# DLRM tower: embedding lookup, pairwise dot products and a three-layer MLP

A Trainium2 kernel in raw Bass, and a series of changes to it. Each change is traced through the code, then its result is given.

For 512 samples in four tiles of 128, the kernel looks up 26 embeddings, forms the dot products of all pairs of 27 vectors and runs three dense layers. Twelve fields are looked up on the tensor engine as one-hot matmuls over tables split into `hi` and `lo`; the other fourteen are fetched into `got` by indirect DMAs issued from Pool, transposed through `turn_ps` and copied into `vecs`. `gram` multiplies each sample's vectors into `gram_ps`, the vector and scalar engines lay the products out in `pairs`, and `turn_pairs` transposes them through `zt_ps` into `zt` for layer 1, the last tile's first third going through `turn_ps[0]` instead. Layers 1 and 2 of tiles 0 to 2 use the two `h1_ps` banks in turn, while the last tile uses `turn_ps`; `h2` is a view of `dist`, which the one-hot marks have finished with by then. Every handover between engines is a counting semaphore incremented by the producing instruction.

## The inputs

The reference program's inputs, by name, type and shape:

~~~text
r_dense_features: float32 [512, 128]
ids: int32 [512, 26]
tbl_0: float32 [125000, 128]
tbl_1: float32 [12500, 128]
tbl_2: float32 [1000, 128]
tbl_3: float32 [12500, 128]
tbl_4: float32 [1000, 128]
tbl_5: float32 [1250, 128]
tbl_6: float32 [1000, 128]
tbl_7: float32 [12500, 128]
tbl_8: float32 [1250, 128]
tbl_9: float32 [1250, 128]
tbl_10: float32 [12500, 128]
tbl_11: float32 [1250, 128]
tbl_12: float32 [1250, 128]
tbl_13: float32 [1000, 128]
tbl_14: float32 [1000, 128]
tbl_15: float32 [1250, 128]
tbl_16: float32 [1250, 128]
tbl_17: float32 [1000, 128]
tbl_18: float32 [1000, 128]
tbl_19: float32 [12500, 128]
tbl_20: float32 [1250, 128]
tbl_21: float32 [12500, 128]
tbl_22: float32 [12500, 128]
tbl_23: float32 [1000, 128]
tbl_24: float32 [1000, 128]
tbl_25: float32 [1250, 128]
W_top1: float32 [607, 512]
b_top1: float32 [512]
W_top2: float32 [512, 256]
b_top2: float32 [256]
W_top3: float32 [256, 1]
~~~

## The kernel

This version passes the check below.

~~~python
from contextlib import ExitStack
import numpy as np
import concourse.bass as bass
from concourse import mybir
F32 = mybir.dt.float32
F32R = mybir.dt.float32r
I32 = mybir.dt.int32
I16 = mybir.dt.int16
ALU = mybir.AluOpType
ACT = mybir.ActivationFunctionType
P = 128
BATCH, DIM, FIELDS = 512, 128, 26
TILES = BATCH // P
SLOTS = FIELDS + 1
HALF = (SLOTS - 1) // 2
ETS = SLOTS + 1
H1, H2 = 512, 256
ONEHOT = [2, 4, 6, 13, 14, 17, 18, 23, 24, 5, 8, 9]
CHUNKS = [8, 8, 8, 8, 8, 8, 8, 8, 8, 10, 10, 10]
NOH = len(ONEHOT)
CH_MAX = max(CHUNKS)
ROW_COLS = CH_MAX
GATHERED = [f for f in range(FIELDS) if f not in ONEHOT]
GROUP = [4, 4, 3, 3]
GROUPS = len(GROUP)
GROUP_AT = [sum(GROUP[:i]) for i in range(GROUPS + 1)]
DENSE_SLOT = 23
SET_SLOT = [0, 2, 4, 6, 8, 10]
GROUP_SLOT = [12, 16, 20, 24]
assert GROUP_AT[-1] == len(GATHERED) and SLOTS % 2 == 1
RAWS = 3
SETS = [[0, 1], [2, 3], [4, 5], [6, 7], [8, 9], [10, 11]]
SET_COUNT = len(SETS)
def unit_columns(u):
    n = [CHUNKS[j] for j in SETS[u // 2]]
    half, rest = min(n) // 2, (min(n) + max(n)) // 2
    cs = [*range(half), *range(min(n), rest)] if u % 2 == 0 else [*range(half, min(n)), *range(rest, max(n))]
    return [(c, s) for c in cs for s in range(len(n)) if c < n[s]]
UNITS = 2 * SET_COUNT
COLS = [unit_columns(u) for u in range(UNITS)]
COLS_MAX = max(len(q) for q in COLS)
MARKS = [[(c, [x for x, _ in q].index(c), [s for x, s in q if x == c][0], [x for x, _ in q].count(c))
          for c in sorted({x for x, _ in q})] for q in COLS]
TURN_BANKS = 3
PARTS = 8
ACT_MARKS = [0, 1, 1, 1, 1, 0, 1, 1, 1, 1, 1, 1]
ACT_AT = [3, 3, 3, 3, 3, 3, 3, 3, 3, 3, 4, 4]
def by_act(u, m):
    return ACT_AT[u] <= m < ACT_AT[u] + ACT_MARKS[u]
DVE_MARKS = [len(MARKS[u]) - ACT_MARKS[u] for u in range(UNITS)]
NEAR = SLOTS - HALF
ZCH = 3
ZF = SLOTS // ZCH
ZK = ZF * HALF
AHEAD = ZF + HALF
BLK = 32
QUADS = P // BLK
NT1, NT2 = H1 // P, H2 // P
def slot_fields():
    at = {DENSE_SLOT: 0}
    for slot, fields in zip(SET_SLOT, SETS):
        at.update({slot + s: 1 + ONEHOT[j] for s, j in enumerate(fields)})
    at.update({GROUP_SLOT[i] + k: 1 + GATHERED[GROUP_AT[i] + k] for i in range(GROUPS) for k in range(GROUP[i])})
    return [at[slot] for slot in range(SLOTS)]
def w1_pair_rows():
    of = slot_fields()
    rows = []
    for f in range(SLOTS):
        for step in range(1, HALF + 1):
            a, b = sorted((of[f], of[(f + step) % SLOTS]))
            if a == 0:
                rows.append(DIM + b - 1)
            else:
                i, j = a - 1, b - 1
                rows.append(DIM + FIELDS + i * FIELDS - i * (i + 1) // 2 + j - i - 1)
    return rows
def dlrm_tower(nc, ids, ids_oh, dense_t, oh_tables, tables, w1_pairs, w1_dense, w2, w3, b1, b2, ident, rows, out):
    ctx = ExitStack()
    with ctx:
        def sb(name, shape, dt=F32):
            return ctx.enter_context(nc.sbuf_tensor(name, shape, dt))
        def psum(name, shape):
            return ctx.enter_context(nc.psum_tensor(name, shape, F32))
        def sem(name):
            return ctx.enter_context(nc.semaphore(name))
        ids_sb = sb("ids_sb", [P, TILES * FIELDS], I32)
        ids_bc = sb("ids_bc", [P, NOH, BATCH], I16)
        ident_sb = sb("ident_sb", [P, P])
        rows_sb = sb("rows_sb", [P, 2 * ROW_COLS + 1])
        raw = sb("raw", [P, RAWS, COLS_MAX * DIM])
        hi = sb("hi", [P, 2, COLS_MAX * DIM], F32R)
        lo = sb("lo", [P, 2, COLS_MAX * DIM], F32R)
        onehot = sb("onehot", [P, 2, COLS_MAX * BATCH], F32R)
        dist = sb("dist", [P, 2 * BATCH])
        vecs = sb("vecs", [P, BATCH, ETS])
        dense = sb("dense", [P, BATCH])
        got = sb("got", [P, TILES, len(GATHERED), DIM])
        zfull = sb("zfull", [P, SLOTS + HALF, BLK])
        pairs = sb("pairs", [P, SLOTS, HALF])
        zt = sb("zt", [ZK, ZCH, P])
        w1p_sb = sb("w1p_sb", [ZK, ZCH, H1])
        w1d_sb = sb("w1d_sb", [P, 2, H1])
        w2_sb = sb("w2_sb", [P, NT1, H2])
        w3_sb = sb("w3_sb", [P, NT2])
        b1_sb = sb("b1_sb", [P, NT1])
        b2_sb = sb("b2_sb", [P, NT2])
        h1 = sb("h1", [P, 2, NT1, P])
        h2 = dist[:].rearrange("p (m b) -> p m b", m=NT2)
        y_sb = sb("y_sb", [P, TILES])
        turn_ps = [psum(f"turn_ps{i}", [P, 512]) for i in range(TURN_BANKS)]
        gram_banks = psum("gram_ps", [P, 2, 512])
        gram_ps = gram_banks[:].rearrange("p s (b g) -> p (s b) g", g=BLK)
        zt_ps = psum("zt_ps", [P, 512])
        h1_banks = psum("h1_ps", [P, 2, 512])
        h1_ps = [h1_banks[:, i, :] for i in range(2)]
        set_banks = [gram_banks, h1_banks]
        h1_at = [[h1_ps[t % 2][:, n * P:(n + 1) * P] for n in range(NT1)] for t in range(TILES - 1)]
        h2_at = [[h1_ps[t % 2][:, m * P:(m + 1) * P] for m in range(NT2)] for t in range(TILES - 1)]
        h1_at.append([turn_ps[1 + n // 2][:, n % 2 * P:(n % 2 + 1) * P] for n in range(NT1)])
        h2_at.append([turn_ps[1 + m][:, 0:P] for m in range(NT2)])
        y_ps = zt_ps[:, ZCH * P:ZCH * P + TILES]
        zt0_ps = turn_ps[0][0:ZK, 0:P]
        ids_in = sem("ids_in")
        rows_in = sem("rows_in")
        bc_in = [sem(f"bc_in{k}") for k in range(SET_COUNT)]
        table_in = [sem(f"table_in{u}") for u in range(UNITS)]
        table0_in = sem("table0_in")
        ident_in = sem("ident_in")
        dense_in = sem("dense_in")
        weights_in = sem("weights_in")
        dense_moved = sem("dense_moved")
        gathered = [[sem(f"gathered{t}_{i}") for i in range(GROUPS)] for t in range(TILES)]
        hi_ready = sem("hi_ready")
        lo_ready = sem("lo_ready")
        oh_dve = sem("oh_dve")
        dist_ready = sem("dist_ready")
        oh_act = sem("oh_act")
        looked_up = sem("looked_up")
        fixed_ready = sem("fixed_ready")
        turned = sem("turned")
        vecs_moved = sem("vecs_moved")
        gram_done = sem("gram_done")
        z_ready = sem("z_ready")
        near_ready = sem("near_ready")
        pairs_ready = sem("pairs_ready")
        zt_done = sem("zt_done")
        zt_ready = sem("zt_ready")
        zt0_ready = sem("zt0_ready")
        w1_summed = sem("w1_summed")
        h1_done = sem("h1_done")
        h1a_ready = sem("h1a_ready")
        h1b_ready = sem("h1b_ready")
        h2_done = sem("h2_done")
        h2_ready = sem("h2_ready")
        h2_far_ready = sem("h2_far_ready")
        y_done = sem("y_done")
        y_ready = sem("y_ready")
        out_done = sem("out_done")
        def walk(f0, f1):
            z = zfull[:]
            return bass.AP(z.tensor, z.offset + BLK + (BLK + 1) * f0, [z.ap[0], [BLK + 1, f1 - f0], [BLK, HALF]])
        def width(u):
            return len(COLS[u]) * DIM
        def dve_marks(u, m):
            return sum(DVE_MARKS[:u]) + sum(not by_act(u, i) for i in range(m))
        def act_marks(u, m):
            return sum(ACT_MARKS[:u]) + sum(by_act(u, i) for i in range(m))
        def mark_of(u, q):
            return [c for c, _, _, _ in MARKS[u]].index(COLS[u][q][0])
        def columns(u, m):
            c, q, s, n = MARKS[u][m]
            j = SETS[u // 2][s]
            there = onehot[:, u % 2, q * BATCH:(q + n) * BATCH].rearrange("p (n b) -> p n b", n=n)
            return there, ids_bc[:, j:j + n, :]
        block = ctx.enter_context(nc.Block())
        @block.sync
        def _(sp):
            half = width(0) // 2
            sp.dma_start(ids_sb[:], ids).then_inc(ids_in, 16)
            sp.dma_start(ids_bc[:, 0:len(SETS[0]), :], ids_oh[0:len(SETS[0])].rearrange("(o j) b -> o j b", o=1).to_broadcast(
                [P, len(SETS[0]), BATCH])).then_inc(bc_in[0], 16)
            sp.dma_start(raw[:, 0, 0:half], oh_tables[0][:, 0:half]).then_inc(table0_in, 16)
            sp.dma_start(raw[:, 0, half:width(0)], oh_tables[0][:, half:]).then_inc(table_in[0], 16)
            for u in range(1, UNITS):
                if u >= RAWS:
                    sp.wait_ge(lo_ready, u - RAWS + 1)
                sp.dma_start(raw[:, u % RAWS, 0:width(u)], oh_tables[u]).then_inc(table_in[u], 16)
                if u == 1:
                    sp.dma_start(ident_sb[:], ident).then_inc(ident_in, 16)
                if u % 2 == 1 and u < UNITS - 1:
                    k = u // 2 + 1
                    j, n = SETS[k][0], len(SETS[k])
                    sp.dma_start(ids_bc[:, j:j + n, :], ids_oh[j:j + n].rearrange("(o j) b -> o j b", o=1).to_broadcast(
                        [P, n, BATCH])).then_inc(bc_in[k], 16)
            sp.dma_start(dense[:], dense_t).then_inc(dense_in, 16)
            for there, here in ((w1p_sb, w1_pairs), (w1d_sb, w1_dense), (w2_sb, w2), (w3_sb, w3), (b1_sb, b1), (b2_sb, b2)):
                sp.dma_start(there[:], here).then_inc(weights_in, 16)
            sp.wait_ge(y_ready, 1)
            sp.dma_start(out, y_sb[:]).then_inc(out_done, 16)
            sp.wait_ge(out_done, 16)
        @block.gpsimd
        def _(pool):
            pool.wait_ge(ids_in, 16)
            for t in range(TILES):
                for i, k in ((i, k) for i in range(GROUPS) for k in range(GROUP_AT[i], GROUP_AT[i + 1])):
                    at = t * FIELDS + GATHERED[k]
                    nc.gpsimd.indirect_dma_start(
                        out=got[:, t, k, :], out_offset=None, in_=tables[k],
                        in_offset=bass.IndirectOffsetOnAxis(ap=ids_sb[:, at:at + 1], axis=0),
                    ).then_inc(gathered[t][i], 16)
        @block.scalar
        def _(act):
            half = width(0) // 2
            act.dma_start(rows_sb[:], rows).then_inc(rows_in, 16)
            def split(u):
                if u >= 2:
                    act.wait_ge(looked_up, u - 1)
                if u == 0:
                    act.wait_ge(table0_in, 16)
                    nc.scalar.activation(hi[:, 0, 0:half], raw[:, 0, 0:half], ACT.Copy).then_inc(hi_ready, 1)
                    act.wait_ge(table_in[0], 16)
                    nc.scalar.activation(hi[:, 0, half:width(0)], raw[:, 0, half:width(0)], ACT.Copy).then_inc(hi_ready, 1)
                else:
                    act.wait_ge(table_in[u], 16)
                    nc.scalar.activation(hi[:, u % 2, 0:width(u)], raw[:, u % RAWS, 0:width(u)], ACT.Copy).then_inc(hi_ready, 1)
            def mark(u):
                act.wait_ge(rows_in, 16)
                act.wait_ge(bc_in[u // 2], 16)
                for m in range(ACT_AT[u], ACT_AT[u] + ACT_MARKS[u]):
                    c, _, _, fields = MARKS[u][m]
                    there, row_numbers = columns(u, m)
                    far = dist[:, 0:fields * BATCH].rearrange("p (n b) -> p n b", n=fields)
                    n = act_marks(u, m)
                    if n > 0:
                        act.wait_ge(oh_act, n)
                    nc.scalar.activation(far, row_numbers, ACT.Square, bias=rows_sb[:, ROW_COLS + c:ROW_COLS + c + 1]
                                         ).then_inc(dist_ready, 1)
                    act.wait_ge(dist_ready, n + 1)
                    nc.scalar.activation(there, far, ACT.Relu, bias=rows_sb[:, 2 * ROW_COLS:], scale=-1.0
                                         ).then_inc(oh_act, 1)
            def move_looked_up(k, b0=0, b1=BATCH):
                act.wait_ge(looked_up, 2 * k + 2)
                at, n = SET_SLOT[k], len(SETS[k])
                nc.scalar.activation(vecs[:, b0:b1, at:at + n], set_banks[k % 2][:, 0:n, b0:b1].rearrange("d s b -> d b s"),
                                     ACT.Copy).then_inc(fixed_ready, 1)
            def move_group(t, i):
                act.wait_ge(turned, GROUPS * t + i + 1)
                nc.scalar.activation(
                    vecs[:, t * P:(t + 1) * P, GROUP_SLOT[i]:GROUP_SLOT[i] + GROUP[i]],
                    turn_ps[(GROUPS * t + i) % TURN_BANKS][:, 0:GROUP[i] * P].rearrange("d (s b) -> d b s", s=GROUP[i]),
                    ACT.Copy).then_inc(vecs_moved, 1)
            def relu_h1a(t):
                act.wait_ge(h1_done, 2 * t + 1)
                for n in range(NT1 // 2):
                    nc.scalar.activation(h1[:, t % 2, n, :], h1_at[t][n], ACT.Relu, bias=b1_sb[:, n:n + 1]).then_inc(h1a_ready, 1)
            def relu_h2(t, ms=range(NT2)):
                act.wait_ge(h2_done, NT2 * t + ms[-1] + 1)
                for m in ms:
                    nc.scalar.activation(h2[:, m, t * P:(t + 1) * P], h2_at[t][m], ACT.Relu, bias=b2_sb[:, m:m + 1]
                                         ).then_inc(h2_ready, 1)
            def near_pairs(t):
                act.wait_ge(z_ready, 2 * t + 1)
                if t > 0:
                    act.wait_ge(zt_done, t)
                nc.scalar.activation(pairs[:, 0:NEAR, :], walk(0, NEAR), ACT.Copy).then_inc(near_ready, 1)
            split(0)
            mark(0)
            split(1)
            mark(1)
            split(2)
            mark(2)
            move_looked_up(0)
            move_group(0, 0)
            split(3)
            mark(3)
            split(4)
            mark(4)
            move_looked_up(1)
            move_group(0, 1)
            split(5)
            mark(5)
            move_group(0, 2)
            split(6)
            mark(6)
            move_looked_up(2)
            move_group(0, 3)
            split(7)
            mark(7)
            split(8)
            mark(8)
            move_looked_up(3)
            move_group(1, 0)
            split(9)
            mark(9)
            move_group(1, 1)
            split(10)
            mark(10)
            move_looked_up(4)
            move_group(1, 2)
            split(11)
            mark(11)
            move_looked_up(5, 0, P)
            move_looked_up(5, P, BATCH)
            move_group(1, 3)
            act.wait_ge(weights_in, 6 * 16)
            move_group(2, 0)
            near_pairs(0)
            near_pairs(1)
            move_group(2, 1)
            relu_h2(0)
            move_group(2, 2)
            move_group(2, 3)
            relu_h2(1)
            move_group(3, 0)
            near_pairs(2)
            move_group(3, 1)
            move_group(3, 2)
            move_group(3, 3)
            act.wait_ge(z_ready, 2 * (TILES - 1) + 1)
            act.wait_ge(zt_done, TILES - 1)
            nc.scalar.activation(pairs[:, 0:ZF, :], walk(0, ZF), ACT.Copy).then_inc(near_ready, 1)
            act.wait_ge(z_ready, 2 * (TILES - 1) + 2)
            nc.scalar.activation(pairs[:, ZF:NEAR, :], walk(ZF, NEAR), ACT.Copy).then_inc(near_ready, 1)
            act.wait_ge(zt_done, TILES)
            nc.scalar.activation(zt[:, 0, :], zt0_ps, ACT.Copy).then_inc(zt0_ready, 1)
            relu_h2(2)
            relu_h1a(TILES - 1)
            relu_h2(TILES - 1, [0])
            act.wait_ge(y_done, 1)
            nc.scalar.activation(y_sb[:], y_ps, ACT.Copy).then_inc(y_ready, 1)
        @block.vector
        def _(dve):
            dve.wait_ge(rows_in, 16)
            for u in range(UNITS):
                if u % 2 == 0:
                    dve.wait_ge(bc_in[u // 2], 16)
                if u >= 2:
                    dve.wait_ge(looked_up, u - 1)
                for m, (c, _, _, _) in enumerate(MARKS[u]):
                    if by_act(u, m):
                        continue
                    there, row_numbers = columns(u, m)
                    nc.vector.tensor_scalar(there, row_numbers, rows_sb[:, c:c + 1], None, ALU.is_equal).then_inc(oh_dve, 1)
                dve.wait_ge(hi_ready, u + 2)
                nc.vector.tensor_tensor(lo[:, u % 2, 0:width(u)], raw[:, u % RAWS, 0:width(u)],
                                        hi[:, u % 2, 0:width(u)], ALU.subtract).then_inc(lo_ready, 1)
            dve.wait_ge(dense_in, 16)
            nc.vector.tensor_copy(vecs[:, :, DENSE_SLOT], dense[:]).then_inc(dense_moved, 1)
            dve.wait_ge(weights_in, 6 * 16)
            nc.vector.tensor_tensor(w1d_sb[:, 0, :], w1d_sb[:, 0, :], w1d_sb[:, 1, :], ALU.add).then_inc(w1_summed, 1)
            def pair_products(t):
                dve.wait_ge(gram_done, t + 1)
                if t > 0:
                    dve.wait_ge(near_ready, t)
                    dve.wait_ge(pairs_ready, t)
                nc.vector.transpose(zfull[:, 0:SLOTS, :], gram_ps[:, :, 0:SLOTS].rearrange("q b g -> q g b")
                                    ).then_inc(z_ready, 1)
                nc.vector.transpose(zfull[:, SLOTS:, :], gram_ps[:, :, 0:HALF].rearrange("q b g -> q g b")
                                    ).then_inc(z_ready, 1)
                dve.wait_ge(z_ready, 2 * t + 2)
                if t > 0:
                    dve.wait_ge(zt_done, t)
                nc.vector.tensor_copy(pairs[:, NEAR:, :], walk(NEAR, SLOTS)).then_inc(pairs_ready, 1)
            def zt_copy(t):
                dve.wait_ge(zt_done, t + 1)
                if t > 0:
                    dve.wait_ge(h1_done, 2 * t)
                nc.vector.tensor_copy(zt[:].rearrange("k c b -> k (c b)"), zt_ps[0:ZK, 0:ZCH * P]
                                      ).then_inc(zt_ready, 1)
            def relu_h1b(t, ns=range(NT1)):
                dve.wait_ge(h1_done, 2 * t + 2)
                for n in ns:
                    nc.vector.tensor_scalar(h1[:, t % 2, n, :], h1_at[t][n], b1_sb[:, n:n + 1], 0.0, ALU.add, ALU.max
                                            ).then_inc(h1b_ready, 1)
            def relu_h2_far(t):
                dve.wait_ge(h2_done, NT2 * t + 2)
                nc.vector.tensor_scalar(h2[:, 1, t * P:(t + 1) * P], h2_at[t][1], b2_sb[:, 1:2], 0.0, ALU.add, ALU.max
                                        ).then_inc(h2_far_ready, 1)
            pair_products(0)
            zt_copy(0)
            pair_products(1)
            relu_h1b(0)
            zt_copy(1)
            relu_h1b(1)
            pair_products(2)
            zt_copy(2)
            relu_h1b(2)
            dve.wait_ge(gram_done, TILES)
            dve.wait_ge(near_ready, TILES - 1)
            dve.wait_ge(pairs_ready, TILES - 1)
            for row, g0, g1 in ((0, 0, AHEAD), (AHEAD, AHEAD, SLOTS), (SLOTS, 0, HALF)):
                nc.vector.transpose(zfull[:, row:row + g1 - g0, :], gram_ps[:, :, g0:g1].rearrange("q b g -> q g b")
                                    ).then_inc(z_ready, 1)
            dve.wait_ge(z_ready, 2 * (TILES - 1) + 3)
            dve.wait_ge(zt_done, TILES - 1)
            nc.vector.tensor_copy(pairs[:, NEAR:, :], walk(NEAR, SLOTS)).then_inc(pairs_ready, 1)
            dve.wait_ge(zt_done, TILES + 1)
            dve.wait_ge(h1_done, 2 * (TILES - 1))
            nc.vector.tensor_copy(zt[:, 1:, :].rearrange("k c b -> k (c b)"), zt_ps[0:ZK, P:ZCH * P]).then_inc(zt_ready, 1)
            relu_h1b(TILES - 1, range(NT1 // 2, NT1))
            relu_h2_far(TILES - 1)
        @block.tensor
        def _(pe):
            def look_up(u):
                banks = set_banks[u // 2 % 2]
                if u >= 4 and u % 2 == 0:
                    pe.wait_ge(fixed_ready, u // 2 - 1)
                for q, (c, s) in enumerate(COLS[u]):
                    m = mark_of(u, q)
                    if by_act(u, m):
                        pe.wait_ge(oh_act, act_marks(u, m) + 1)
                    else:
                        pe.wait_ge(oh_dve, dve_marks(u, m) + 1)
                    if q == 0:
                        pe.wait_ge(hi_ready, u + 2 if u > 0 else 1)
                    if u == 0 and q == len(COLS[0]) // 2:
                        pe.wait_ge(hi_ready, 2)
                    nc.tensor.matmul(banks[:, s, :], hi[:, u % 2, q * DIM:(q + 1) * DIM],
                                     onehot[:, u % 2, q * BATCH:(q + 1) * BATCH], start=(c == 0), stop=False)
                pe.wait_ge(lo_ready, u + 1)
                for q, (c, s) in enumerate(COLS[u]):
                    last = nc.tensor.matmul(banks[:, s, :], lo[:, u % 2, q * DIM:(q + 1) * DIM],
                                            onehot[:, u % 2, q * BATCH:(q + 1) * BATCH], start=False,
                                            stop=(c == CHUNKS[SETS[u // 2][s]] - 1))
                last.then_inc(looked_up, 1)
            def turn_group(t, i):
                n = GROUPS * t + i
                pe.wait_ge(gathered[t][i], 16 * GROUP[i])
                if n >= TURN_BANKS:
                    pe.wait_ge(vecs_moved, n + 1 - TURN_BANKS)
                for k in range(GROUP[i]):
                    last = nc.tensor.transpose(turn_ps[n % TURN_BANKS][:, k * P:(k + 1) * P], got[:, t, GROUP_AT[i] + k, :],
                                               ident_sb[:])
                last.then_inc(turned, 1)
            def gram(t, part=0, parts=1):
                if part == 0:
                    pe.wait_ge(vecs_moved, GROUPS * t + GROUPS)
                    if t > 0:
                        pe.wait_ge(z_ready, 2 * t)
                for b in range(BLK * part // parts, BLK * (part + 1) // parts):
                    for j in range(QUADS):
                        v = vecs[:, t * P + BLK * j + b, 0:SLOTS]
                        last = nc.tensor.matmul(gram_ps[BLK * j:BLK * j + SLOTS, b, 0:SLOTS], v, v,
                                                start=True, stop=True)
                if part == parts - 1:
                    last.then_inc(gram_done, 1)
            def turn_pairs(t, c0=0):
                pe.wait_ge(near_ready, t + 1 if c0 == 0 else t + 2)
                for c in range(c0, ZCH):
                    if ZF * (c + 1) > NEAR >= ZF * c:
                        pe.wait_ge(pairs_ready, t + 1)
                    last = nc.tensor.transpose(zt_ps[0:ZK, c * P:(c + 1) * P],
                                               pairs[:, ZF * c:ZF * (c + 1), :].rearrange("b f s -> b (f s)"),
                                               ident_sb[:])
                last.then_inc(zt_done, 1)
            def first_of_bank(t, n):
                return n == 0 or (t == TILES - 1 and n == NT1 // 2)
            def layer1_dense(t, parts=range(NT1)):
                for n in parts:
                    nc.tensor.matmul(h1_at[t][n], w1d_sb[:, 0, n * P:(n + 1) * P], dense[:, t * P:(t + 1) * P],
                                     start=first_of_bank(t, n), stop=False, skip_group_check=True)
            def layer1_pairs(t, parts=range(NT1), c0=0):
                pe.wait_ge(zt_ready, t + 1)
                for n in parts:
                    for c in range(c0, ZCH):
                        last = nc.tensor.matmul(h1_at[t][n], w1p_sb[:, c, n * P:(n + 1) * P], zt[:, c, :],
                                                start=False, stop=(c == ZCH - 1), skip_group_check=True)
                    if n % 2 == 1:
                        last.then_inc(h1_done, 1)
            def layer2(t):
                one_bank = t < TILES - 1
                for m in range(NT2):
                    for n in range(NT1):
                        if m == 0 and n == 0:
                            if one_bank:
                                pe.wait_ge(h1b_ready, NT1 * (t + 1))
                            else:
                                pe.wait_ge(h1a_ready, NT1 // 2)
                        if m == 0 and n >= NT1 // 2 and not one_bank:
                            pe.wait_ge(h1b_ready, NT1 * t + n - NT1 // 2 + 1)
                        last = nc.tensor.matmul(h2_at[t][m], w2_sb[:, n, m * P:(m + 1) * P], h1[:, t % 2, n, :],
                                                start=(n == 0 and not (one_bank and m > 0)), stop=(n == NT1 - 1),
                                                skip_group_check=True)
                    last.then_inc(h2_done, 1)
            def layer3(t):
                for m in range(NT2):
                    if t == TILES - 1 and m == NT2 - 1:
                        pe.wait_ge(h2_far_ready, 1)
                    else:
                        pe.wait_ge(h2_ready, NT2 * t + m + 1)
                    last = nc.tensor.matmul(y_ps[:, t:t + 1], h2[:, m, t * P:(t + 1) * P], w3_sb[:, m:m + 1],
                                            start=(m == 0), stop=(m == NT2 - 1))
                if t == TILES - 1:
                    last.then_inc(y_done, 1)
            look_up(0)
            look_up(1)
            pe.wait_ge(ident_in, 16)
            turn_group(0, 0)
            look_up(2)
            look_up(3)
            turn_group(0, 1)
            look_up(4)
            turn_group(0, 2)
            look_up(5)
            turn_group(0, 3)
            look_up(6)
            look_up(7)
            turn_group(1, 0)
            look_up(8)
            turn_group(1, 1)
            look_up(9)
            turn_group(1, 2)
            look_up(10)
            look_up(11)
            turn_group(1, 3)
            pe.wait_ge(fixed_ready, SET_COUNT)
            pe.wait_ge(dense_moved, 1)
            gram(0, 0, PARTS)
            pe.wait_ge(weights_in, 6 * 16)
            pe.wait_ge(w1_summed, 1)
            gram(0, 1, PARTS)
            pe.wait_ge(fixed_ready, SET_COUNT + 1)
            layer1_dense(0, [0])
            gram(0, 2, PARTS)
            gram(0, 3, PARTS)
            layer1_dense(0, [1])
            gram(0, 4, PARTS)
            gram(0, 5, PARTS)
            layer1_dense(0, [2])
            gram(0, 6, PARTS)
            layer1_dense(0, [3])
            gram(0, 7, PARTS)
            turn_group(2, 0)
            layer1_dense(1, [0, 1])
            gram(1, 0, PARTS)
            gram(1, 1, PARTS)
            layer1_dense(1, [2])
            gram(1, 2, PARTS)
            gram(1, 3, PARTS)
            turn_pairs(0)
            gram(1, 4, PARTS)
            gram(1, 5, PARTS)
            layer1_dense(1, [3])
            gram(1, 6, PARTS)
            gram(1, 7, PARTS)
            layer1_pairs(0)
            turn_pairs(1)
            turn_group(2, 1)
            layer1_pairs(1)
            layer2(0)
            turn_group(2, 2)
            turn_group(2, 3)
            layer2(1)
            pe.wait_ge(h2_ready, NT2)
            gram(2, 0, PARTS)
            gram(2, 1, PARTS)
            layer1_dense(2, [0])
            gram(2, 2, PARTS)
            gram(2, 3, PARTS)
            layer1_dense(2, [1])
            gram(2, 4, PARTS)
            gram(2, 5, PARTS)
            layer1_dense(2, [2])
            gram(2, 6, PARTS)
            layer1_dense(2, [3])
            gram(2, 7, PARTS)
            turn_group(3, 0)
            layer3(0)
            layer3(1)
            turn_pairs(2)
            turn_group(3, 1)
            layer1_pairs(2)
            turn_group(3, 2)
            turn_group(3, 3)
            pe.wait_ge(vecs_moved, GROUPS * (TILES - 1) + 2)
            layer1_dense(3, [0])
            gram(3, 0, PARTS)
            gram(3, 1, PARTS)
            layer1_dense(3, [1])
            gram(3, 2, PARTS)
            gram(3, 3, PARTS)
            layer1_dense(3, [2])
            gram(3, 4, PARTS)
            gram(3, 5, PARTS)
            layer1_dense(3, [3])
            gram(3, 6, PARTS)
            gram(3, 7, PARTS)
            layer2(2)
            pe.wait_ge(near_ready, TILES)
            nc.tensor.transpose(zt0_ps, pairs[:, 0:ZF, :].rearrange("b f s -> b (f s)"), ident_sb[:]).then_inc(zt_done, 1)
            turn_pairs(TILES - 1, 1)
            pe.wait_ge(zt0_ready, 1)
            for n in range(NT1):
                nc.tensor.matmul(h1_at[TILES - 1][n], w1p_sb[:, 0, n * P:(n + 1) * P], zt[:, 0, :],
                                 start=False, stop=False, skip_group_check=True)
            layer1_pairs(TILES - 1, c0=1)
            layer3(2)
            layer2(TILES - 1)
            layer3(TILES - 1)
def kernel(**inputs):
    import concourse.bacc as bacc
    from concourse.bass_utils import run_bass_kernel_spmd
    a = {k: np.asarray(v) for k, v in inputs.items()}
    ids = a["ids"]
    w1 = a["W_top1"]
    row_of = (np.arange(P)[:, None] + P * np.arange(CH_MAX)[None, :]).astype(np.float32)
    rows = np.concatenate([row_of, -row_of, np.ones((P, 1), np.float32)], axis=1)
    arrays = {
        "ids": ids.reshape(P, TILES * FIELDS),
        "ids_oh": np.concatenate([ids[:, f].reshape(P, TILES).T.reshape(BATCH) for f in ONEHOT]).reshape(NOH, BATCH).astype(np.int16),
        "dense_t": a["r_dense_features"].reshape(P, TILES, DIM).transpose(2, 1, 0).reshape(DIM, BATCH),
        "w1_pairs": w1[w1_pair_rows()].reshape(ZCH, ZK, H1).transpose(1, 0, 2),
        "w1_dense": np.stack([w1[:DIM], w1[-DIM:]], axis=1),
        "w2": a["W_top2"].reshape(NT1, P, H2).transpose(1, 0, 2),
        "w3": a["W_top3"].reshape(NT2, P).T,
        "b1": a["b_top1"].reshape(NT1, P).T,
        "b2": a["b_top2"].reshape(NT2, P).T,
        "ident": np.eye(P, dtype=np.float32),
        "rows": rows,
    }
    padded = [np.concatenate([a[f"tbl_{f}"], np.zeros((n * P - len(a[f"tbl_{f}"]), DIM), np.float32)])
              for f, n in zip(ONEHOT, CHUNKS)]
    for u in range(UNITS):
        arrays[f"oh_{u}"] = np.concatenate([padded[SETS[u // 2][s]][c * P:(c + 1) * P] for c, s in COLS[u]], axis=1)
    for f in GATHERED:
        arrays[f"tbl_{f}"] = a[f"tbl_{f}"]
    arrays = {k: np.ascontiguousarray(v) for k, v in arrays.items()}
    nc = bacc.Bacc("TRN2", target_bir_lowering=False, num_devices=1)
    d = {k: nc.dram_tensor(k, v.shape, mybir.dt.from_np(v.dtype), kind="ExternalInput").ap()
         for k, v in arrays.items()}
    y = nc.dram_tensor("y", (BATCH, 1), F32, kind="ExternalOutput").ap()
    dlrm_tower(nc, d["ids"], d["ids_oh"], d["dense_t"], [d[f"oh_{u}"] for u in range(UNITS)],
               [d[f"tbl_{f}"] for f in GATHERED], d["w1_pairs"], d["w1_dense"], d["w2"], d["w3"],
               d["b1"], d["b2"], d["ident"], d["rows"], y.rearrange("(p t) o -> p (t o)", t=TILES))
    r = run_bass_kernel_spmd(nc, [arrays], core_ids=[0])
    return r.results[0]["y"]
~~~

## The check

Each version is built for the chip and then run in the instruction-level simulator with its race detector on. The run must end, and the outputs must be finite and agree with the reference within bounds. A version can fail by a data race (a PSUM bank conflict among them), a semaphore race, a deadlock, NaN or inf, wrong values, a read of memory that it has not written, or a refusal by the build. The simulator fills memory that was never written with NaN and refuses most reads of bytes that still belong to an earlier tile.

## Change 1, to the kernel above

~~~diff
--- before.py
+++ after.py
@@ -42,6 +42,7 @@
 MARKS = [[(c, [x for x, _ in q].index(c), [s for x, s in q if x == c][0], [x for x, _ in q].count(c))
           for c in sorted({x for x, _ in q})] for q in COLS]
 TURN_BANKS = 3
+RESTS_FROM = 36
 PARTS = 8
 ACT_MARKS = [0, 1, 1, 1, 1, 0, 1, 1, 1, 1, 1, 1]
 ACT_AT = [3, 3, 3, 3, 3, 3, 3, 3, 3, 3, 4, 4]
@@ -107,6 +108,7 @@
         h1 = sb("h1", [P, 2, NT1, P])
         h2 = dist[:].rearrange("p (m b) -> p m b", m=NT2)
         y_sb = sb("y_sb", [P, TILES])
+        rest = sb("rest", [P, 512])
         turn_ps = [psum(f"turn_ps{i}", [P, 512]) for i in range(TURN_BANKS)]
         gram_banks = psum("gram_ps", [P, 2, 512])
         gram_ps = gram_banks[:].rearrange("p s (b g) -> p (s b) g", g=BLK)
@@ -156,6 +158,7 @@
         y_done = sem("y_done")
         y_ready = sem("y_ready")
         out_done = sem("out_done")
+        rested = sem("rested")
         def walk(f0, f1):
             z = zfull[:]
             return bass.AP(z.tensor, z.offset + BLK + (BLK + 1) * f0, [z.ap[0], [BLK + 1, f1 - f0], [BLK, HALF]])
@@ -204,6 +207,11 @@
             for t in range(TILES):
                 for i, k in ((i, k) for i in range(GROUPS) for k in range(GROUP_AT[i], GROUP_AT[i + 1])):
                     at = t * FIELDS + GATHERED[k]
+                    if t * len(GATHERED) + k >= RESTS_FROM:
+                        rests = t * len(GATHERED) + k - RESTS_FROM
+                        if rests > 0:
+                            pool.wait_ge(rested, rests)
+                        nc.gpsimd.memset(rest[:], 0.0).then_inc(rested, 1)
                     nc.gpsimd.indirect_dma_start(
                         out=got[:, t, k, :], out_offset=None, in_=tables[k],
                         in_offset=bass.IndirectOffsetOnAxis(ap=ids_sb[:, at:at + 1], axis=0),
@@ -379,8 +387,8 @@
             pair_products(0)
             zt_copy(0)
             pair_products(1)
+            zt_copy(1)
             relu_h1b(0)
-            zt_copy(1)
             relu_h1b(1)
             pair_products(2)
             zt_copy(2)
~~~

The change has Pool run a `memset` of a new buffer `rest` before each gather from the thirty-seventh on, chained through a new semaphore `rested`, and moves `zt_copy(1)` ahead of `relu_h1b(0)`. Two things are to be checked: whether each `memset` of `rest` is ordered after the one before it, and whether the waits of `zt_copy(1)` can be met before the tensor engine needs `relu_h1b(0)`.

`rests` is the gather's number minus `RESTS_FROM = 36`, so gathers 36 to 55 bring twenty `memset`s with `rests` running from 0 to 19. Each carries `.then_inc(rested, 1)`, and all but the first stand behind `pool.wait_ge(rested, rests)`. The Trainium skill's page "GPSIMD Engine Reference" says that a completed Pool instruction releases what waits on its semaphore. A `memset` with `rests` = r therefore starts only after the r before it have completed, and each wait needs only earlier Pool instructions.

`zt_copy(1)` waits for `zt_done` 2 and `h1_done` 2. The tensor engine issues `layer1_pairs(0)`, `turn_pairs(1)`, `turn_group(2, 1)`, `layer1_pairs(1)`, `layer2(0)`. The first brings `h1_done` to 2 and waits only for `zt_copy(0)`; the second brings `zt_done` to 2 and needs `near_pairs(1)` and `pair_products(1)`, which precedes `zt_copy(1)`. `h1b_ready` 4, the count from `relu_h1b(0)`, is first awaited in `layer2(0)`. Meanwhile `relu_h1b(0)` reads `h1_ps[0]` and `layer1_pairs(1)` writes the other bank.

Verdict: it passes the check.

Result: the version passed the check.

## Change 2, to the kernel above

~~~diff
--- before.py
+++ after.py
@@ -42,6 +42,7 @@
 MARKS = [[(c, [x for x, _ in q].index(c), [s for x, s in q if x == c][0], [x for x, _ in q].count(c))
           for c in sorted({x for x, _ in q})] for q in COLS]
 TURN_BANKS = 3
+PAUSES = (39, 41, 51)
 PARTS = 8
 ACT_MARKS = [0, 1, 1, 1, 1, 0, 1, 1, 1, 1, 1, 1]
 ACT_AT = [3, 3, 3, 3, 3, 3, 3, 3, 3, 3, 4, 4]
@@ -204,6 +205,8 @@
             for t in range(TILES):
                 for i, k in ((i, k) for i in range(GROUPS) for k in range(GROUP_AT[i], GROUP_AT[i + 1])):
                     at = t * FIELDS + GATHERED[k]
+                    if t * len(GATHERED) + k in PAUSES:
+                        pool.wait_ge(gram_done, PAUSES.index(t * len(GATHERED) + k) + 1)
                     nc.gpsimd.indirect_dma_start(
                         out=got[:, t, k, :], out_offset=None, in_=tables[k],
                         in_offset=bass.IndirectOffsetOnAxis(ap=ids_sb[:, at:at + 1], axis=0),
@@ -252,12 +255,11 @@
             def relu_h1a(t):
                 act.wait_ge(h1_done, 2 * t + 1)
                 for n in range(NT1 // 2):
-                    nc.scalar.activation(h1[:, t % 2, n, :], h1_at[t][n], ACT.Relu, bias=b1_sb[:, n:n + 1]).then_inc(h1a_ready, 1)
-            def relu_h2(t, ms=range(NT2)):
-                act.wait_ge(h2_done, NT2 * t + ms[-1] + 1)
-                for m in ms:
-                    nc.scalar.activation(h2[:, m, t * P:(t + 1) * P], h2_at[t][m], ACT.Relu, bias=b2_sb[:, m:m + 1]
-                                         ).then_inc(h2_ready, 1)
+                    nc.scalar.activation(h1[:, t % 2, n, :], h1_at[t][n], ACT.Relu,
+                                         bias=b1_sb[:, n:n + 1]).then_inc(h1a_ready, 1)
+            def relu_h2(t):
+                act.wait_ge(h2_done, NT2 * t + 1)
+                nc.scalar.activation(h2[:, 0, t * P:(t + 1) * P], h2_at[t][0], ACT.Relu, bias=b2_sb[:, 0:1]).then_inc(h2_ready, 1)
             def near_pairs(t):
                 act.wait_ge(z_ready, 2 * t + 1)
                 if t > 0:
@@ -306,7 +308,9 @@
             move_group(2, 0)
             near_pairs(0)
             near_pairs(1)
+            relu_h1a(0)
             move_group(2, 1)
+            relu_h1a(1)
             relu_h2(0)
             move_group(2, 2)
             move_group(2, 3)
@@ -314,6 +318,7 @@
             move_group(3, 0)
             near_pairs(2)
             move_group(3, 1)
+            relu_h1a(2)
             move_group(3, 2)
             move_group(3, 3)
             act.wait_ge(z_ready, 2 * (TILES - 1) + 1)
@@ -325,7 +330,7 @@
             nc.scalar.activation(zt[:, 0, :], zt0_ps, ACT.Copy).then_inc(zt0_ready, 1)
             relu_h2(2)
             relu_h1a(TILES - 1)
-            relu_h2(TILES - 1, [0])
+            relu_h2(TILES - 1)
             act.wait_ge(y_done, 1)
             nc.scalar.activation(y_sb[:], y_ps, ACT.Copy).then_inc(y_ready, 1)
         @block.vector
@@ -367,11 +372,11 @@
                     dve.wait_ge(h1_done, 2 * t)
                 nc.vector.tensor_copy(zt[:].rearrange("k c b -> k (c b)"), zt_ps[0:ZK, 0:ZCH * P]
                                       ).then_inc(zt_ready, 1)
-            def relu_h1b(t, ns=range(NT1)):
+            def relu_h1b(t):
                 dve.wait_ge(h1_done, 2 * t + 2)
-                for n in ns:
-                    nc.vector.tensor_scalar(h1[:, t % 2, n, :], h1_at[t][n], b1_sb[:, n:n + 1], 0.0, ALU.add, ALU.max
-                                            ).then_inc(h1b_ready, 1)
+                for n in range(NT1 // 2, NT1):
+                    nc.vector.tensor_scalar(h1[:, t % 2, n, :], h1_at[t][n], b1_sb[:, n:n + 1], 0.0,
+                                            ALU.add, ALU.max).then_inc(h1b_ready, 1)
             def relu_h2_far(t):
                 dve.wait_ge(h2_done, NT2 * t + 2)
                 nc.vector.tensor_scalar(h2[:, 1, t * P:(t + 1) * P], h2_at[t][1], b2_sb[:, 1:2], 0.0, ALU.add, ALU.max
@@ -382,6 +387,8 @@
             relu_h1b(0)
             zt_copy(1)
             relu_h1b(1)
+            relu_h2_far(0)
+            relu_h2_far(1)
             pair_products(2)
             zt_copy(2)
             relu_h1b(2)
@@ -397,7 +404,8 @@
             dve.wait_ge(zt_done, TILES + 1)
             dve.wait_ge(h1_done, 2 * (TILES - 1))
             nc.vector.tensor_copy(zt[:, 1:, :].rearrange("k c b -> k (c b)"), zt_ps[0:ZK, P:ZCH * P]).then_inc(zt_ready, 1)
-            relu_h1b(TILES - 1, range(NT1 // 2, NT1))
+            relu_h2_far(2)
+            relu_h1b(TILES - 1)
             relu_h2_far(TILES - 1)
         @block.tensor
         def _(pe):
@@ -472,22 +480,18 @@
                 for m in range(NT2):
                     for n in range(NT1):
                         if m == 0 and n == 0:
+                            pe.wait_ge(h1a_ready, NT1 // 2 * (t + 1))
                             if one_bank:
-                                pe.wait_ge(h1b_ready, NT1 * (t + 1))
-                            else:
-                                pe.wait_ge(h1a_ready, NT1 // 2)
+                                pe.wait_ge(h1b_ready, NT1 // 2 * (t + 1))
                         if m == 0 and n >= NT1 // 2 and not one_bank:
-                            pe.wait_ge(h1b_ready, NT1 * t + n - NT1 // 2 + 1)
+                            pe.wait_ge(h1b_ready, NT1 // 2 * t + n - NT1 // 2 + 1)
                         last = nc.tensor.matmul(h2_at[t][m], w2_sb[:, n, m * P:(m + 1) * P], h1[:, t % 2, n, :],
                                                 start=(n == 0 and not (one_bank and m > 0)), stop=(n == NT1 - 1),
                                                 skip_group_check=True)
                     last.then_inc(h2_done, 1)
             def layer3(t):
                 for m in range(NT2):
-                    if t == TILES - 1 and m == NT2 - 1:
-                        pe.wait_ge(h2_far_ready, 1)
-                    else:
-                        pe.wait_ge(h2_ready, NT2 * t + m + 1)
+                    pe.wait_ge(h2_far_ready if m else h2_ready, t + 1)
                     last = nc.tensor.matmul(y_ps[:, t:t + 1], h2[:, m, t * P:(t + 1) * P], w3_sb[:, m:m + 1],
                                             start=(m == 0), stop=(m == NT2 - 1))
                 if t == TILES - 1:
@@ -551,7 +555,8 @@
             turn_group(2, 2)
             turn_group(2, 3)
             layer2(1)
-            pe.wait_ge(h2_ready, NT2)
+            pe.wait_ge(h2_ready, 1)
+            pe.wait_ge(h2_far_ready, 1)
             gram(2, 0, PARTS)
             gram(2, 1, PARTS)
             layer1_dense(2, [0])
~~~

The change pauses three gathers on `gram_done` and, for every tile, splits the two ReLU layers between the scalar and vector engines, `h2` staying a view of `dist`. Two things are to be checked: whether the vector engine's writes to `h2` are ordered after the scalar engine's last use of `dist`, and whether no two engines access one `h1_ps` bank at the same time.

`mark` reads `dist` in a Relu that increments `oh_act`; `ACT_MARKS` sums to 10, and `look_up(11)` waits for `oh_act` 10. `layer2(0)` follows on the tensor engine, where matmuls complete in program order, and its last matmul brings `h2_done` to 2. `relu_h2_far(0)` waits for that 2, so the vector engine's writes to `h2` come after the scalar engine's last use of `dist`.

For tile 0, `h1_at` is four 128-column slices of `h1_ps[0]`: 512 fp32 columns, one 2 KiB bank. `layer1_pairs(0)` runs three matmuls per slice and increments `h1_done` after n = 1 and n = 3. The new `relu_h1a(0)` waits for `2 * t + 1` = 1, so the scalar engine may read slices 0 and 1 while the six matmuls of slices 2 and 3 write the same bank on all 128 partitions. The Trainium skill's page "PSUM — Partial Sum Buffer" calls this a collision even at disjoint columns.

`relu_h2(0)` repeats the fault at `h2_done` 1 with m = 1 still being written, but `layer2(0)` first needs `h1a_ready` 2.

Verdict: it fails with a data race.

Result: the version failed with a data race.

~~~text
PsumBankConflict: PSUM bank conflict (core 0): Activation READ(h1_ps) and the earlier PE WRITE(h1_ps) both use PSUM bank 6, partitions 0-31, and nothing orders them: the earlier instruction is PE instruction #515 and engine Activation is only synchronized with PE instructions through #509. Two engines may not access one 2048-byte PSUM bank within the same 32-partition quadrant at the same time, reads included and whether or not their bytes overlap (here partitions 0-127 on PE and 0-127 on Activation): the bank is one single-ported RAM per partition and the hardware does not arbitrate. On trn2 the NEFF runs to completion and NRT reports TRAINIUM_NC_ERROR_TYPE_PSUM_COLLISION (NRT_EXEC_COMPLETED_WITH_ERR, code 1004), a colliding read can return corrupted data and a colliding Activation or DVE write is mostly dropped; measured for every pairing of a PE write, an Activation read or write and a DVE read or write in one block, clean across quadrants and across banks. Order the two with a semaphore wait, or put them on different banks. (neuron-cc's scheduler fences such pairs, in a pass concourse does not run; Tile serializes the accesses to each PSUM bank.)
[cut]
~~~

## Change 3, to the kernel above

~~~diff
--- before.py
+++ after.py
@@ -42,6 +42,7 @@
 MARKS = [[(c, [x for x, _ in q].index(c), [s for x, s in q if x == c][0], [x for x, _ in q].count(c))
           for c in sorted({x for x, _ in q})] for q in COLS]
 TURN_BANKS = 3
+PAUSES = (39, 41, 52)
 PARTS = 8
 ACT_MARKS = [0, 1, 1, 1, 1, 0, 1, 1, 1, 1, 1, 1]
 ACT_AT = [3, 3, 3, 3, 3, 3, 3, 3, 3, 3, 4, 4]
@@ -204,6 +205,8 @@
             for t in range(TILES):
                 for i, k in ((i, k) for i in range(GROUPS) for k in range(GROUP_AT[i], GROUP_AT[i + 1])):
                     at = t * FIELDS + GATHERED[k]
+                    if t * len(GATHERED) + k in PAUSES:
+                        pool.wait_ge(gram_done, PAUSES.index(t * len(GATHERED) + k) + 1)
                     nc.gpsimd.indirect_dma_start(
                         out=got[:, t, k, :], out_offset=None, in_=tables[k],
                         in_offset=bass.IndirectOffsetOnAxis(ap=ids_sb[:, at:at + 1], axis=0),
~~~

The change makes Pool wait on `gram_done` before three of its gathers, those numbered 39, 41 and 52. Two things are to be checked: whether each awaited `gram_done` count is reached without data from the gathers held behind that wait, and whether `turn_group` still waits for every gather of its group, through `gathered`, before it reads `got`.

Gathers are numbered `t * 14 + k`: 39 and 41 are the first and last of group 3 of tile 2, and 52 is the last of group 2 of tile 3. `gram_done` 1 comes from `gram(0, 7, PARTS)`, ahead of which the tensor engine turns only tiles 0 and 1, gathers 0 to 27. `gram_done` 2 comes from `gram(1, 7, PARTS)`, which adds `turn_group(2, 0)`, gathers 28 to 31. `gram_done` 3 comes from `gram(2, 7, PARTS)`; it needs `vecs_moved` 12, hence gathers up to 41, and `turn_group(3, 0)` is issued after it. The held gathers start at 39, 41 and 52, so each count is reached without them.

`turn_group` still waits for `gathered[t][i]` to reach `16 * GROUP[i]`. Group 3 of tile 2 holds gathers 39, 40 and 41, and group 2 of tile 3 holds 50, 51 and 52. Each group's semaphore gets three increments of 16, and 48 is awaited. That is the full count of all three DMAs, and every gather writes its own slice `got[:, t, k, :]`.

Verdict: it passes the check.

Result: the version passed the check.

## Change 4, to the kernel above

~~~diff
--- before.py
+++ after.py
@@ -42,6 +42,7 @@
 MARKS = [[(c, [x for x, _ in q].index(c), [s for x, s in q if x == c][0], [x for x, _ in q].count(c))
           for c in sorted({x for x, _ in q})] for q in COLS]
 TURN_BANKS = 3
+RESTS_FROM = 36
 PARTS = 8
 ACT_MARKS = [0, 1, 1, 1, 1, 0, 1, 1, 1, 1, 1, 1]
 ACT_AT = [3, 3, 3, 3, 3, 3, 3, 3, 3, 3, 4, 4]
@@ -107,6 +108,7 @@
         h1 = sb("h1", [P, 2, NT1, P])
         h2 = dist[:].rearrange("p (m b) -> p m b", m=NT2)
         y_sb = sb("y_sb", [P, TILES])
+        rest = sb("rest", [P, 512])
         turn_ps = [psum(f"turn_ps{i}", [P, 512]) for i in range(TURN_BANKS)]
         gram_banks = psum("gram_ps", [P, 2, 512])
         gram_ps = gram_banks[:].rearrange("p s (b g) -> p (s b) g", g=BLK)
@@ -204,6 +206,8 @@
             for t in range(TILES):
                 for i, k in ((i, k) for i in range(GROUPS) for k in range(GROUP_AT[i], GROUP_AT[i + 1])):
                     at = t * FIELDS + GATHERED[k]
+                    if t * len(GATHERED) + k >= RESTS_FROM:
+                        nc.gpsimd.memset(rest[:], 0.0)
                     nc.gpsimd.indirect_dma_start(
                         out=got[:, t, k, :], out_offset=None, in_=tables[k],
                         in_offset=bass.IndirectOffsetOnAxis(ap=ids_sb[:, at:at + 1], axis=0),
@@ -379,8 +383,8 @@
             pair_products(0)
             zt_copy(0)
             pair_products(1)
+            zt_copy(1)
             relu_h1b(0)
-            zt_copy(1)
             relu_h1b(1)
             pair_products(2)
             zt_copy(2)
~~~

The change has Pool run a `memset` of a new buffer `rest` before each gather from the thirty-seventh on, and moves `zt_copy(1)` ahead of `relu_h1b(0)`. Two things are to be checked: whether the waits of `zt_copy(1)` can be met before the tensor engine needs `relu_h1b(0)`, and whether successive writes of `rest` are ordered as the race detector requires.

On the vector queue `zt_copy(1)` now follows `pair_products(1)` and waits for `zt_done` 2 and `h1_done` 2. `layer1_pairs(0)` gives the second, `turn_pairs(1)` the first, and both are issued before `layer2(0)`, where the tensor engine first awaits `h1b_ready` 4 from `relu_h1b(0)`. What those two need, `zt_ready` 1, `near_ready` 2 and `pairs_ready` 2, comes from `zt_copy(0)`, `near_pairs(1)` and `pair_products(1)`, none of which stands behind the moved copy. The new order closes no circle.

Gathers 36 to 55 each now follow `nc.gpsimd.memset(rest[:], 0.0)`, twenty writes of the same 128 x 512 fp32 buffer. The `memset` carries no `.then_inc`, and between the one before gather 36 and the one before gather 37 Pool has only an `indirect_dma_start`, with no wait. The Trainium skill's page "GPSIMD Engine Reference" says that completion does not hold back the next Pool instruction, so the second write of `rest` is unordered with the first, which the detector refuses. A chip would not be harmed: each core writes the same zeros to its own 16 partitions.

Verdict: it fails with a data race.

Result: the version failed with a data race.

~~~text
RaceCondition: Single-core race (core 0)
WRITE(rest) without proper synchronization with prior op WRITE(rest) which is Pool instruction #41, but this WRITE is only synchronized with Pool instructions through #4.
Prior Instruction I-203 :  PL Memset out=[dt.float32@rest_set:[[512, 128], [1, 512]]] mode=Const constant=0 
Current Instruction I-207 :  PL Memset out=[dt.float32@rest_set:[[512, 128], [1, 512]]] mode=Const constant=0 
~~~

## Change 5, on top of change 3

~~~diff
--- before.py
+++ after.py
@@ -42,7 +42,7 @@
 MARKS = [[(c, [x for x, _ in q].index(c), [s for x, s in q if x == c][0], [x for x, _ in q].count(c))
           for c in sorted({x for x, _ in q})] for q in COLS]
 TURN_BANKS = 3
-PAUSES = (39, 41, 52)
+PAUSES = (39, 41, 51)
 PARTS = 8
 ACT_MARKS = [0, 1, 1, 1, 1, 0, 1, 1, 1, 1, 1, 1]
 ACT_AT = [3, 3, 3, 3, 3, 3, 3, 3, 3, 3, 4, 4]
~~~

The change moves the third of Pool's waits on `gram_done` one gather earlier, from gather 52 to gather 51. Two things are to be checked: whether `gram_done` reaches 3 without data from gather 51 or any later one, and whether `gathered[3][2]` still reaches the count that `turn_group(3, 2)` awaits before it reads `got`.

`gram_done` is incremented once per tile, by the last matmul of parts 7, so it reaches 3 at `gram(2, 7, PARTS)`. Part 0 of that tile waits for `vecs_moved` 12, the three tiles' twelve group copies, whose data are gathers 0 to 41. The waits before gathers 39 and 41 ask for counts 1 and 2, from tiles 0 and 1. On the tensor engine every `turn_group(3, i)` comes after `gram(2, 7, PARTS)`, so nothing that leads to the third count needs the gathers of tile 3, which are 42 to 55. Gather 51 can wait for it.

Gather 51 is t = 3, k = 9. `GROUP_AT` puts k = 8, 9 and 10 into group 2, so `gathered[3][2]` gets 16 from each of gathers 50, 51 and 52. Gather 50 is issued before the pause, and 51 and 52 after it, each with its `.then_inc(gathered[t][i], 16)`. `turn_group(3, 2)` waits for `16 * GROUP[i]` = 48, the full completion count of all three. By its place after `gram(2, 7, PARTS)`, Pool's wait can be released before that read.

Verdict: it passes the check.

Result: the version passed the check.
